# A change to a kernel

A Trainium2 kernel in raw Bass. Each change is traced through the code before it is run; then its result is given, and at the end why.

## The inputs

From the reference program:

~~~python
kernel_name = 'mk_flamingo_gated_d1_seqx_r4_635fb9'
~~~

The reference program's inputs, by name, type and shape:

~~~text
x: float32 [32, 128, 512]
ctx_512: float32 [32, 128, 128]
g_xattn: float32 [1]
g_ffn: float32 [1]
L0_xattn_Wq: float32 [2048, 512]
L0_xattn_w_kc_q: float32 [16, 128, 384]
L0_xattn_w_kc_kv: float32 [16, 128, 128]
L0_xattn_W_qr: float32 [16, 384, 64]
L0_xattn_W_kr: float32 [16, 128, 64]
L0_xattn_Wo: float32 [512, 2048]
L0_ffn_router: float32 [512, 8]
L0_ffn_w_up_gate: float32 [8, 512, 704]
L0_ffn_w_down: float32 [8, 352, 512]
L0_ffn_shared_w_up_gate: float32 [512, 2816]
L0_ffn_shared_w_down: float32 [1408, 512]
~~~

## The kernel

This version passes the check below. Parts that the changes do not touch are left out, as marked.

~~~python
from contextlib import ExitStack
import concourse.bass as bass
from concourse import mybir
F32 = mybir.dt.float32
BF16 = mybir.dt.bfloat16
I32 = mybir.dt.int32
ALU = mybir.AluOpType
ACT = mybir.ActivationFunctionType
AX = mybir.AxisListType
P = 128
NB = 32
S = 128
D = 512
KT = D // P
H = 16
R = 64
DQ = 384
NPAIR = H // 2
UPB = 4
NU = NB * UPB
NG = NB // 2
EPS = 1e-5
RSQRT_SEED = float(0x5F3759DF)
RSQRT_OPS = 17
E = 8
I = 352
CAP = 1280
J = 1408
JT = J // P
SLICE = KT * 2 * P + D
PIECE = SLICE // 2
IT = 3
IW = [P, P, I - 2 * P]
XW = KT * 2 * I + IT * D
XPIECE = XW // 4
TPX = CAP // P
NQ = E * TPX // 2
HI, LO = 0, 1
PASSES = ((HI, HI), (HI, LO), (LO, HI))
FIRST_STEP, LOOP_STEP, LOOPS, LAST_STEP = -24, 16, 5, 135
FFN_FIRST = 98
BODY = 16
def build(nc, x, kv_t, kv_n, gates, Wq, w_qk, W_qr, W_kr, w_kv, Wo_t, router, tables, ident, w_shared, w_expert,
          route_const, token_ids, out):
    ctx = ExitStack()
    with ctx:
        def sem(name):
            return ctx.enter_context(nc.semaphore(name))
        def bank(name):
            return ctx.enter_context(nc.psum_tensor(name, [P, 512], F32))
        ARENA = 52900
        arena = ctx.enter_context(nc.sbuf_tensor("arena", [P, ARENA], F32))
        taken = [0]
        def words(n):
            at = taken[0]
            taken[0] += n
            assert taken[0] <= ARENA, taken[0]
            return arena[:, at:at + n]
        def halves(region):
            return region.bitcast(BF16)
        ident_sb = words(P)
# ... lines 62 to 67 left out
        one, waited = words(1), words(16)
        zero_ids = words(E * CAP // P).bitcast(I32)
        logits = words(NB * E).rearrange("p (b e) -> p b e", e=E)
        slot_of = words(2 * NB).bitcast(I32).rearrange("p (b c) -> p b c", c=2)
        scatter_to = words(2 * NB).bitcast(I32).rearrange("p (b c) -> p b c", c=2)
        weight_of = words(2 * NB).rearrange("p (b c) -> p b c", c=2)
        bm_at = taken[0]
        B_region = words(2 * KT * H * R // 2)
        B_w = halves(B_region).rearrange("p (l t n) -> p l t n", l=2, t=KT)
        M_region = words(2 * H * D // 2)
        M_w = halves(M_region).rearrange("p (l h n) -> p l h n", l=2, h=H)
        BM_region = arena[:, bm_at:taken[0]]
        k_region = words(2 * NPAIR * 512)
        work_at = taken[0]
        Kr_w = halves(words(H * R)).rearrange("p (l n) -> p l n", l=2)
        q_region = words(2 * NPAIR * 256)
        qT = [halves(q_region[:, g * 2048:(g + 1) * 2048]).rearrange("p (l m n) -> p l m n", l=2, m=NPAIR)
              for g in range(2)]
        kblk = [halves(k_region[:, g * 4096:(g + 1) * 4096]).rearrange("p (l m b n) -> p l m b n", l=2, m=NPAIR, b=2)
                for g in range(2)]
        xT1_region = words(2 * KT * 256)
        xT1 = [halves(xT1_region[:, g * 1024:(g + 1) * 1024]).rearrange("p (l t n) -> p l t n", l=2, t=KT)
               for g in range(2)]
        kvT_region = words(2 * 256)
        kvT = [halves(kvT_region[:, g * 256:(g + 1) * 256]).rearrange("p (l n) -> p l n", l=2) for g in range(2)]
        kvN_region = words(2 * 256)
        kvN = [halves(kvN_region[:, g * 256:(g + 1) * 256]).rearrange("p (l b n) -> p l b n", l=2, b=2)
               for g in range(2)]
        kvT_raw = words(512).rearrange("p (r n) -> p r n", r=2)
        kvN_raw = words(256).rearrange("p (b n) -> p b n", b=2)
        rope_a = words(256)
        rope_b = words(256)
        prob_region = words(4 * 512)
        prob = prob_region.rearrange("p (u h n) -> p u h n", u=4, h=4)
        kr_at = taken[0]
        pT_region = words(512)
        pT = halves(pT_region).rearrange("p (l n) -> p l n", l=2)
        cT_region = words(512)
        cT = halves(cT_region).rearrange("p (l h n) -> p l h n", l=2, h=4)
        neg_max = words(16).rearrange("p (u h) -> p u h", u=4)
        den = words(16).rearrange("p (u h) -> p u h", u=4)
# ... lines 109 to 114 left out
        xT32 = words(2 * D).rearrange("p (b n) -> p b n", b=2)
        xT2 = [halves(words(D)).rearrange("p (l t n) -> p l t n", l=2, t=KT) for _ in range(2)]
        stats = words(4 * 6).rearrange("p (c n) -> p c n", c=4)
        mean = words(4)
# ... lines 119 to 127 left out
        Wq_sb = M_region.rearrange("p (h d) -> p h d", h=H)
        A_w = halves(prob_region[:, 0:H * R]).rearrange("p (l h r) -> p l h r", l=2, h=H)
        Wq_w = [halves(r).rearrange("p (l h d) -> p l h d", l=2, h=H // 2) for r in (k_region[:, 4096:], stage[:, 0:4096])]
        assert pT_region.shape == cT_region.shape
# ... lines 132 to 142 left out
        def reuse(n, r=1):
            at = used[r]
            used[r] += n
            assert used[r] <= spare[r].shape[1], (used, spare[r].shape)
            return spare[r][:, at:at + n]
# ... lines 148 to 171 left out
        rt_c = either[:, 11 * N8 + 2 * NB:11 * N8 + 3 * NB]
        score_bank = [bank("score0"), bank("score1")]
        t_bank = bank("t_bank")
        c_bank = bank("c_bank")
        o_bank = [bank("o0"), bank("o1")]
        p_bank = bank("p_bank")
        m_bank = bank("m_bank")
        ab_bank = [score_bank[0], score_bank[1], o_bank[0], o_bank[1]]
        acc_bank = [o_bank[0], o_bank[1], t_bank, c_bank]
        gate_bank = [score_bank[0], p_bank]
        up_bank = [score_bank[1], m_bank]
        xt_bank = [t_bank, c_bank]
        gu_bank = [score_bank[0], score_bank[1]]
        xd_bank = [o_bank[0], o_bank[1]]
        x1_d = nc.dram_tensor("x1_d", [NB, S, D], F32, kind="Internal").ap()
        xn2_d = nc.dram_tensor("xn2_d", [NB, S, D], F32, kind="Internal").ap()
        xT2_d = nc.dram_tensor("xT2_d", [NB, P, 2 * D], BF16, kind="Internal").ap()
        y_d = nc.dram_tensor("y_d", [8, S, D], F32, kind="Internal").ap()
        slot_token_d = nc.dram_tensor("slot_token_d", [E * CAP, 1], I32, kind="Internal").ap()
        xrow_d = nc.dram_tensor("xrow_d", [E * CAP, D], F32, kind="Internal").ap()
        const_in, table_in = sem("const_in"), sem("table_in")
        wa_in = [sem(f"wa_in{i}") for i in range(4)]
        wq_in = [sem("wq_in0"), sem("wq_in1")]
        kr_in = sem("kr_in")
        wo_in = [sem(f"wo_in{i}") for i in range(4)]
        a_mm, a_hi, a_lo, b_mm, b_hi, b_lo = sem("a_mm"), sem("a_hi"), sem("a_lo"), sem("b_mm"), sem("b_hi"), sem("b_lo")
        kr_hi, kr_lo = sem("kr_hi"), sem("kr_lo")
        wq_hi, wq_lo = sem("wq_hi"), [sem("wq_lo_even"), sem("wq_lo_odd")]
        mf_hi, mf_lo = sem("mf_hi"), sem("mf_lo")
        m_mm, m_hi, m_lo = sem("m_mm"), sem("m_hi"), sem("m_lo")
        tanh_done, kblk_zero = sem("tanh_done"), sem("kblk_zero")
        xln_in, kvt_in, kvn_in = sem("xln_in"), sem("kvt_in"), sem("kvn_in")
        xres_in = [sem("xres_in0"), sem("xres_in1")]
        x1_out = [sem("x1_out0"), sem("x1_out1")]
        xn2_out = [sem("xn2_out0"), sem("xn2_out1")]
        xT2_out = [sem("xT2_out0"), sem("xT2_out1")]
        scored, maxed, exped, inverted, normed = (sem("scored"), sem("maxed"), sem("exped"), sem("inverted"),
                                                  sem("normed"))
        pt_mm, pt_hi, pt_lo = sem("pt_mm"), sem("pt_hi"), sem("pt_lo")
        ct_mm, ct_hi, ct_lo = sem("ct_mm"), sem("ct_hi"), sem("ct_lo")
        o_mm, x1_done = sem("o_mm"), sem("x1_done")
        pr_mm, pr_hi, pr_lo = sem("pr_mm"), sem("pr_hi"), sem("pr_lo")
        ln_mm = {"l1": sem("l1_mm"), "l2": sem("l2_mm")}
        ln_up = {"l1": sem("l1_up"), "l2": sem("l2_up")}
        ln_lo = {"l1": sem("l1_lo"), "l2": sem("l2_lo")}
        lg_mm, lg_up = sem("lg_mm"), sem("lg_up")
# ... lines 218 to 239 left out
        def wait(eng, s, c, per, it):
            if it is None:
                if c > 0:
                    eng.wait_ge(s, c)
            else:
                assert c > 0
                eng.wait_ge(s, it * per + c)
        def at(c, per, it):
            return c if it is None else it * per + c
        def run_steps(eng, step, between={}):
            for k in range(-12, LOOP_STEP):
                step(k, None)
            with eng.Fori(0, LOOPS) as it:
                for k in range(LOOP_STEP, LOOP_STEP + BODY):
                    step(k, it)
            for k in range(LOOP_STEP + BODY * LOOPS, LAST_STEP + 1):
                if k in between:
                    between[k]()
                step(k, None)
        def within(i, n):
            return 0 <= i < n
        def run_shared(eng, step):
            for v in range(22, 33):
                step(v, None)
            with eng.Fori(0, 2) as it:
                for v in range(33, 55):
                    step(v, it)
            for v in range(77, 89):
                step(v, None)
        def run_experts(eng, step, after_first=None):
            step(-1, None)
            if after_first is not None:
                after_first()
            for k in range(3):
                step(k, None)
            with eng.Fori(0, 3) as it:
                for k in range(3, 13):
                    step(k, it)
            for k in range(33, NQ + 1):
                step(k, None)
        def attention_over(eng):
            for s, c in ((o_mm, NB), (x1_done, NB), (lg_mm, NB), (lg_up, NB), (xn2_ready, NB), (ln_lo["l2"], NB),
                         (ropeN_step, 6 * NG)):
                eng.wait_ge(s, c)
            for p in range(2):
                for s in (x1_out, xn2_out, xT2_out):
                    eng.wait_ge(s[p], 16 * NB // 2)
        @block.sync
        def _(sp):
# ... lines 289 to 332 left out
            def load_m(h):
                wait(sp, mf_lo, h - 3, 0, None)
                sp.dma_start(mf_ring[:, h % 4, 0:D], wo_h[h]).then_inc(wo_in[h % 4], 16)
                sp.dma_start(mf_ring[:, h % 4, D:], w_kv[h]).then_inc(wo_in[h % 4], 16)
            def load_wsh(n):
                sp.wait_ge(m_mm, H)
                wait(sp, wsh_lo, n - 2, 0, None)
                sp.dma_start(wsh_raw[:, n % 3, :], w_shared[n // 2, :, (n % 2) * PIECE:(n % 2 + 1) * PIECE])\
                    .then_inc(wsh_in[n % 3], 16)
            def load_wx(n, it):
                wait(sp, wx_lo, n - 1, 8, it)
                sp.dma_start(wx_raw[:, n % 2, :], w_x[at(n // 4, 2, it), n % 4]).then_inc(wx_in[n % 2], 16)
# ... lines 345 to 347 left out
            def load_a(c):
                heads = slice(4 * c, 4 * c + 4)
                sp.dma_start(wqk_sb[:, :, heads, :].rearrange("p t h k -> p t (h k)"), w_qk4[c]).then_inc(wa_in[c], 16)
                sp.dma_start(wqr_sb[:, :, heads, :].rearrange("p t h r -> p t (h r)"), W_qr4[c]).then_inc(wa_in[c], 16)
# ... lines 352 to 375 left out
            def first_rows():
                sp.wait_ge(scored, NU)
                sp.dma_start(xs[0], xT2_g[0]).then_inc(xs_in[0], 16)
# ... lines 379 to 398 left out
            def load_ids(e, it):
                wait(sp, xt_mm, 5 * (e - 1), 10, it)
                sp.dma_start(ids[:, e % 2, :], ids_e[at(e, 2, it)]).then_inc(ids_in[e % 2], 16)
# ... lines 402 to 426 left out
            def shared_step(v, it):
                g, m = v // JT, v % JT
                if v in (28, 32):
                    sp.wait_ge(y_out, 16 * (12 if v == 28 else 16))
                    sp.dma_start(y_sb, y_t[1] if v == 28 else x1_t[2]).then_inc(y_in, 16)
                if 24 <= v < 32:
                    t = v - 24
# ... lines 434 to 443 left out
            def store_out(t, c, it):
                wait(sp, comb_2, c + 1, 8, it)
                sp.dma_start(out[at(t, 8, it)], y_sb[:, t % 4, :]).then_inc(y_out, 16)
# ... lines 447 to 452 left out
        def _(pe):
            def step(k, it):
                m = k % 8
                u = k
                if within(u, NU):
                    b, hg = u // 4, u % 4
                    wait(pe, ct_lo, u + 1, 16, it)
                    if hg == 0:
                        wait(pe, x1_done, b - 1, 4, it)
                        if u == 0:
                            pe.wait_ge(m_lo, H)
                    n = 0
                    for h in range(4):
                        for a, w in PASSES:
                            mm = pe.matmul(o_bank[b % 2][:, :], lhsT=cT[:, a, h, :], rhs=M_w[:, w, 4 * hg + h, :],
                                           start=(hg == 0 and n == 0), stop=(hg == 3 and n == 11))
                            n += 1
                    if hg == 3:
                        mm.then_inc(o_mm, 1)
                u = k + 1
                if within(u, NU):
# ... lines 474 to 476 left out
                    if u % 8 == 0:
                        wait(pe, ropeN_step, 6 * (g + 1), 12, it)
                    for n, (a, w) in enumerate(PASSES):
                        mm = pe.matmul(c_bank[:, :], lhsT=kvN[g % 2][:, a, b % 2, :], rhs=pT[:, w, :],
                                       start=(n == 0), stop=(n == 2))
                    mm.then_inc(ct_mm, 1)
                u = k + 2
                if within(u, NU):
                    wait(pe, normed, u + 1, 16, it)
                    wait(pe, pt_lo, u, 16, it)
                    for h in range(4):
                        mm = pe.transpose(t_bank[:, h * S:(h + 1) * S], prob[:, u % 4, h, :], ident_sb)
                    mm.then_inc(pt_mm, 1)
                u = k + 4
                if within(u, NU):
                    g, b, hg = u // 8, u // 4, u % 4
                    wait(pe, exped, u - 1, 16, it)
                    wait(pe, pr_lo, 8 * g + 2 * hg + 2, 16, it)
                    for pr in range(2):
                        mp = 2 * hg + pr
                        for n, (a, w) in enumerate(PASSES):
                            mm = pe.matmul(score_bank[u % 2][:, pr * 256:(pr + 1) * 256],
                                           lhsT=qT[g % 2][:, a, mp, (b % 2) * S:(b % 2 + 1) * S],
                                           rhs=kblk[g % 2][:, w, mp, b % 2, :], start=(n == 0), stop=(n == 2))
                    mm.then_inc(scored, 1)
                q = k + 12
                if within(q, 8 * NG):
                    g, j = q // 8, q % 8
                    wait(pe, pr_lo, q, 16, it)
                    if q in (0, 4):
                        pe.wait_ge(b_lo, 4 + q)
                    if q == 1:
                        pe.wait_ge(kr_lo, 1)
                    if j == 0:
                        wait(pe, ln_lo["l1"], 2 * (g + 1), 4, it)
                    if j == 1:
                        wait(pe, ropeT_step, 5 * (g + 1), 10, it)
                    for half in range(2):
                        mp = 2 * (j // 2) + half
                        cols = slice(mp * P, (mp + 1) * P)
                        o = p_bank[:, half * 256:(half + 1) * 256]
                        if j % 2 == 0:
                            for n in range(3 * KT):
                                t, (a, w) = n // 3, PASSES[n % 3]
                                mm = pe.matmul(o, lhsT=B_w[:, a, t, cols], rhs=xT1[g % 2][:, w, t, :],
                                               start=(n == 0), stop=(n == 3 * KT - 1))
                        else:
                            for n, (a, w) in enumerate(PASSES):
                                mm = pe.matmul(o, lhsT=Kr_w[:, a, cols], rhs=kvT[g % 2][:, w, :],
                                               start=(n == 0), stop=(n == 2))
                    mm.then_inc(pr_mm, 1)
# ... lines 528 to 531 left out
            def misc_free(t1, b, bl, it):
                for s, c, top in ((ln_lo["l1"], t1, NB), (ln_up["l2"], b, NB), (lg_up, bl, NB)):
                    wait(pe, s, min(c, top) if it is None else c, 4, it)
            def misc(k, it):
                m = k % 8
# ... lines 537 to 549 left out
                if m in (6, 7):
                    b = 2 * (c - 1) + m - 6
                    if within(b, NB):
# ... lines 553 to 557 left out
                        mm.then_inc(lg_mm, 1)
            def ln_transposes(rows, done):
                for t in range(KT):
                    mm = pe.transpose(m_bank[:, t * P:(t + 1) * P], rows[:, t * P:(t + 1) * P], ident_sb)
                mm.then_inc(done, 1)
            def fuse_m(h):
                pe.wait_ge(mf_lo, h + 1)
                if h < 2:
                    pe.wait_ge(b_lo, 5 + h)
                else:
                    pe.wait_ge(m_lo, h - 1)
                for n, (a, w) in enumerate(PASSES):
                    mm = pe.matmul(o_bank[h % 2][:, :], lhsT=mf_w[:, h % 4, a, D:], rhs=mf_w[:, h % 4, w, 0:D],
                                   start=(n == 0), stop=(n == 2))
                mm.then_inc(m_mm, 1)
            for half in range(2):
                for h in range(8):
# ... lines 575 to 583 left out
            for n in range(8):
# ... lines 585 to 592 left out
                for h in range(8):
                    for i, (a, w) in enumerate(PASSES):
                        mm = pe.matmul(ab_bank[(n + 2) % 4][:, h * R:(h + 1) * R],
                                       lhsT=Wq_w[half][:, a, h, t * P:(t + 1) * P], rhs=A_w[:, w, 8 * half + h, :],
                                       start=(i == 0), stop=(i == 2))
                mm.then_inc(b_mm, 1)
            pe.wait_ge(const_in, 64)
            def gate_up(v, it, parts=(0, 1)):
# ... lines 601 to 630 left out
            def first_gate_up():
                gate_up(0, None)
            def first_down():
                pe.wait_ge(x1_done, NB)
                down(0, None)
# ... lines 636 to 638 left out
            for v in range(22):
                if v == 4:
# ... lines 641 to 643 left out
                    pe.matmul(gate_bank[0][:, N8:2 * N8], lhsT=route_sb[:, P:2 * P], rhs=mask32,
                              start=True, stop=True).then_inc(ranked, 1)
                    down(3, None)
                    pe.wait_ge(rank_up, 1)
# ... lines 648 to 654 left out
            def rest_of_tile():
                gate_up(22, None, (1,))
                pe.wait_ge(h_mul, 23)
# ... lines 658 to 693 left out
            def expert_down(q, b, it):
# ... lines 695 to 699 left out
                for j in range(IT):
                    for n, (a, w) in enumerate(PASSES):
                        col = KT * 2 * I + j * D
                        mm = pe.matmul(xd_bank[b][:, :], lhsT=hx[q % 2][0:IW[j], a, j, b * P:(b + 1) * P],
# ... lines 704 to 708 left out
            def shared_step(v, it):
                if 22 < v < 88:
                    gate_up(v, it)
                if v > 22:
                    down(v - 1, it)
            run_shared(pe, shared_step)
        @block.scalar
        def _(act):
            def step(k, it):
                m = k % 8
                u = k + 1
                if within(u, NU):
                    wait(act, ct_mm, u + 1, 16, it)
                    act.copy(cT[:, HI].rearrange("p h n -> p (h n)"), c_bank[:, :]).then_inc(ct_hi, 1)
                u = k + 2
                if within(u, NU):
                    wait(act, pt_mm, u + 1, 16, it)
                    act.copy(pT[:, HI, :], t_bank[:, :]).then_inc(pt_hi, 1)
                if k % 2 == 1:
                    upper_piece(k + 12, it)
                u = k + 4
                if within(u, NU):
                    wait(act, maxed, u + 1, 16, it)
                    for h in range(4):
                        mm = act.activation(prob[:, u % 4, h, :], score_bank[u % 2][:, h * S:(h + 1) * S], ACT.Exp,
                                            bias=neg_max[:, u % 4, h:h + 1], accum_out=den[:, u % 4, h:h + 1])
                    mm.then_inc(exped, 1)
                if k % 2 == 0:
                    upper_piece(k + 12, it)
                if -12 <= k < -4:
                    for h in (2 * (k + 12) + 4, 2 * (k + 12) + 5):
                        if h < H:
                            upper_mf(h)
                    for h in (2 * (k + 12), 2 * (k + 12) + 1):
                        act.wait_ge(m_mm, h + 1)
                        act.copy(M_w[:, HI, h, :], o_bank[h % 2][:, :]).then_inc(m_hi, 1)
                c = k // 8
                if m in (2, 3):
                    t1 = 2 * (c + 2) + m - 2
                    if within(t1, NB):
                        g = t1 // 2
                        wait(act, ln_mm["l1"], t1 + 1, 4, it)
                        act.copy(xT1[g % 2][:, HI, :, (t1 % 2) * S:(t1 % 2 + 1) * S],
                                 m_bank[:, :].rearrange("p (t n) -> p t n", t=KT)).then_inc(ln_up["l1"], 1)
                if m in (4, 5):
                    b = 2 * (c - 1) + m - 4
                    if within(b, NB):
                        wait(act, ln_mm["l2"], b + 1, 4, it)
                        wait(act, ln_lo["l2"], b - 1, 4, it)
                        wait(act, xT2_out[b % 2], 16 * (b // 2), 32, it)
                        act.copy(xT32[:, b % 2, :], m_bank[:, :])
                        act.copy(xT2[b % 2][:, HI].rearrange("p t n -> p (t n)"),
                                 m_bank[:, :]).then_inc(ln_up["l2"], 1)
                if m in (6, 7):
                    b = 2 * (c - 1) + m - 6
                    if within(b, NB):
                        wait(act, lg_mm, b + 1, 4, it)
                        act.copy(logits[:, b, :] if it is None else logits[:, bass.ds(at(b, 4, it), 1), :],
                                 m_bank[:, 0:E] if it is None else
                                 m_bank[:, 0:E].rearrange("p (o e) -> p o e", o=1)).then_inc(lg_up, 1)
                if it is None and within(k - FFN_FIRST, 12):
                    split_wsh(k - FFN_FIRST)
            def upper_mf(h):
                act.wait_ge(wo_in[h % 4], 32 * (h // 4 + 1))
                wait(act, m_mm, h - 3, 0, None)
                act.copy(mf_w[:, h % 4, HI, :], mf_ring[:, h % 4, :]).then_inc(mf_hi, 1)
            def upper_piece(q, it):
                if within(q, 8 * NG):
                    wait(act, pr_mm, q + 1, 16, it)
                    g, j = q // 8, q % 8
                    jp = slice(2 * (j // 2), 2 * (j // 2) + 2)
                    if j % 2 == 0:
                        act.copy(qT[g % 2][:, HI, jp, :],
                                 p_bank[:, :].rearrange("p (m n) -> p m n", m=2)).then_inc(pr_hi, 1)
                    else:
                        if q in (1, 9):
                            act.wait_ge(kblk_zero, 1 + q // 9)
                        for s in range(2):
                            i = act.copy(kblk[g % 2][s * R:(s + 1) * R, HI, jp, :, s * S:(s + 1) * S],
                                         p_bank[s * R:(s + 1) * R, :].rearrange("p (m b n) -> p m b n", m=2, b=2))
                        i.then_inc(pr_hi, 1)
            def split_wsh(n):
                act.wait_ge(wsh_in[n % 3], 16 * (n // 3 + 1))
                act.copy(wsh[n // 2][:, HI, (n % 2) * PIECE:(n % 2 + 1) * PIECE], wsh_raw[:, n % 3, :])\
                    .then_inc(wsh_hi, 1)
            def split_wx(n, it):
                e, r = n // 4, n % 4
                wait(act, wx_in[n % 2], 16 * (n // 2 + 1), 64, it)
                if r == 0:
                    wait(act, xd_mm, 10 * (e - 1), 20, it)
                act.copy(wx[e % 2][:, HI, r * XPIECE:(r + 1) * XPIECE], wx_raw[:, n % 2, :]).then_inc(wx_hi, 1)
            def upper_a(half):
                act.wait_ge(a_mm, half + 1)
                act.copy(A_w[:, HI, 8 * half:8 * half + 8, :].rearrange("p h r -> p (h r)"),
                         ab_bank[half][:, :]).then_inc(a_hi, 1)
            def upper_wq(h):
                if h % 8 == 0:
                    act.wait_ge(wq_in[h // 8], 16)
                act.copy(Wq_w[h // 8][:, HI, h % 8, :], Wq_sb[:, h, :]).then_inc(wq_hi, 1)
            def upper_b(n):
                act.wait_ge(b_mm, n + 1)
                act.copy(B_w[:, HI, n % KT, (n // KT) * 512:(n // KT + 1) * 512],
                         ab_bank[(n + 2) % 4][:, :]).then_inc(b_hi, 1)
            upper_a(0)
# ... lines 813 to 823 left out
            act.wait_ge(kr_in, 16)
            act.copy(Kr_w[:, HI, :], kr_stage).then_inc(kr_hi, 1)
            act.wait_ge(const_in, 64)
            act.activation(tanh_sb, gate_sb, ACT.Tanh).then_inc(tanh_done, 1)
            for n in range(4, 8):
                upper_b(n)
            def silu_step(v, it):
                wait(act, gu_mm, v + 1, 22, it)
                act.activation(silu[v % 2], gate_bank[v % 2][:, :], ACT.Silu).then_inc(silu_done, 1)
            def first_silu():
                silu_step(0, None)
# ... lines 835 to 837 left out
            for v in range(1, 22):
# ... lines 839 to 841 left out
                if v == 4:
                    act.wait_ge(ranked, 1)
                    act.copy(rt_rank, gate_bank[0][:, 0:N8])
                    act.copy(rt_count, gate_bank[0][:, N8:2 * N8]).then_inc(rank_up, 1)
                if v > 1:
                    silu_step(v, None)
# ... lines 848 to 872 left out
            def row_out(n1, it):
                wait(act, xd_mm, n1 + 1, 20, it)
                wait(act, xo_out[n1 % 4], 16 * (n1 // 4), 80, it)
                act.copy(xo[:, n1 % 4, :], xd_bank[n1 % 2][:, :]).then_inc(xo_up, 1)
            def tile_22():
                silu_step(22, None)
            run_experts(act, expert_step, tile_22)
            def shared_step(v, it):
                if 22 < v < 88:
                    silu_step(v, it)
            run_shared(act, shared_step)
        @block.vector
        def _(dve):
            def lower(dst, src, hi):
                return dve.tensor_tensor(dst, src, hi, ALU.subtract)
            def step(k, it):
# ... lines 889 to 891 left out
                def links(*which):
                    if m in (0, 1) and (within(g2, NG) or within(g1, NG)):
                        for i in which:
                            rsqrt_link(i, g2, g1, it)
                u = k + 3
                if within(u, NU):
                    wait(dve, exped, u + 1, 16, it)
                    dve.reciprocal(rden[:, u % 4, :], den[:, u % 4, :]).then_inc(inverted, 1)
                links(*((1, 2) if m == 0 else (10, 11)))
                if k % 4 == 3 and within(k // 4, NB):
                    b = k // 4
                    wait(dve, o_mm, b + 1, 4, it)
                    wait(dve, xres_in[b % 2], 16 * (b // 2 + 1), 32, it)
                    if b == 0:
                        dve.wait_ge(tanh_done, 1)
                    dve.scalar_tensor_tensor(out=x1[:, b % 2, :], in0=o_bank[b % 2][:, :], scalar=tanh_sb[:, 0:1],
                                             in1=x1[:, b % 2, :], op0=ALU.mult, op1=ALU.add).then_inc(x1_done, 1)
                u = k + 1
                if within(u, NU):
                    wait(dve, ct_hi, u + 1, 16, it)
                    lower(cT[:, LO].rearrange("p h n -> p (h n)"), c_bank[:, :],
                          cT[:, HI].rearrange("p h n -> p (h n)")).then_inc(ct_lo, 1)
                links(*((3, 4) if m == 0 else (12, 13)))
                u = k + 2
                if within(u, NU):
                    wait(dve, pt_hi, u + 1, 16, it)
                    lower(pT[:, LO, :], t_bank[:, :], pT[:, HI, :]).then_inc(pt_lo, 1)
                links(*((5,) if m == 0 else (14,)))
                u = k + 4
                if within(u, NU):
                    wait(dve, scored, u + 1, 16, it)
                    dve.tensor_reduce(neg_max[:, u % 4, :], score_bank[u % 2][:, :].rearrange("p (h n) -> p h n", h=4),
                                      AX.X, ALU.max, negate=True).then_inc(maxed, 1)
                links(*((6, 7) if m == 0 else (15, 16)))
                q = k + 12
                if within(q, 8 * NG):
                    wait(dve, pr_hi, q + 1, 16, it)
                    g, j = q // 8, q % 8
                    jp = slice(2 * (j // 2), 2 * (j // 2) + 2)
                    if j % 2 == 0:
                        lower(qT[g % 2][:, LO, jp, :], p_bank[:, :].rearrange("p (m n) -> p m n", m=2),
                              qT[g % 2][:, HI, jp, :]).then_inc(pr_lo, 1)
                    else:
                        for s in range(2):
                            rows, cols = slice(s * R, (s + 1) * R), slice(s * S, (s + 1) * S)
                            i = lower(kblk[g % 2][rows, LO, jp, :, cols],
                                      p_bank[rows, :].rearrange("p (m b n) -> p m b n", m=2, b=2),
                                      kblk[g % 2][rows, HI, jp, :, cols])
                        i.then_inc(pr_lo, 1)
                if m in (2, 3):
                    t1 = 2 * (c + 2) + m - 2
                    if within(t1, NB):
                        wait(dve, ln_up["l1"], t1 + 1, 4, it)
                        dst = xT1[(t1 // 2) % 2][:, :, :, (t1 % 2) * S:(t1 % 2 + 1) * S]
                        lower(dst[:, LO], m_bank[:, :].rearrange("p (t n) -> p t n", t=KT),
                              dst[:, HI]).then_inc(ln_lo["l1"], 1)
                links(*((8, 9) if m == 0 else (17,)))
                if m == 1:
                    norms(g2, g1, it)
                if -12 <= k < -4:
                    for h in (2 * (k + 12), 2 * (k + 12) + 1):
                        dve.wait_ge(m_hi, h + 1)
                        lower(M_w[:, LO, h, :], o_bank[h % 2][:, :], M_w[:, HI, h, :]).then_inc(m_lo, 1)
                if k % 4 == 3 and within(k // 4, NB):
                    b = k // 4
# ... lines 957 to 963 left out
            def rsqrt_link(i, g2, g1, it):
                has2, has1 = within(g2, NG), within(g1, NG)
                cols = slice(0 if has2 else 2, 4 if has1 else 2)
                v, y, n = var_eps[:, cols], rstd[:, cols], newton[:, cols]
                m_e, m_o, q_e, q_o = (stats[:, cols, f] for f in (1, 4, 2, 5))
                mu, dif = mean[:, cols], mean_dif[:, cols]
                if i == 1:
                    if has2:
# ... lines 972 to 997 left out
                else:
                    ins = dve.tensor_tensor(y, y, n, ALU.mult)
                ins.then_inc(rsqrt_step, 1)
            def norms(g2, g1, it):
                if within(g2, NG) or within(g1, NG):
# ... lines 1003 to 1015 left out
            def lower_a(half):
                dve.wait_ge(a_hi, half + 1)
                lower(A_w[:, LO, 8 * half:8 * half + 8, :].rearrange("p h r -> p (h r)"), ab_bank[half][:, :],
                      A_w[:, HI, 8 * half:8 * half + 8, :].rearrange("p h r -> p (h r)")).then_inc(a_lo, 1)
            def lower_wq(h):
                dve.wait_ge(wq_hi, h + 1)
                lower(Wq_w[h // 8][:, LO, h % 8, :], Wq_sb[:, h, :], Wq_w[h // 8][:, HI, h % 8, :])\
                    .then_inc(wq_lo[0], 1)
            def lower_b(n):
                dve.wait_ge(b_hi, n + 1)
                cols = slice((n // KT) * 512, (n // KT + 1) * 512)
                lower(B_w[:, LO, n % KT, cols], ab_bank[(n + 2) % 4][:, :], B_w[:, HI, n % KT, cols]).then_inc(b_lo, 1)
            for k in range(FIRST_STEP, -14):
                step(k, None)
# ... lines 1030 to 1038 left out
            dve.wait_ge(kr_hi, 1)
            lower(Kr_w[:, LO, :], kr_stage, Kr_w[:, HI, :]).then_inc(kr_lo, 1)
            for n in range(4, 8):
                lower_b(n)
            run_steps(dve, step)
            def hidden(v, it):
                wait(dve, silu_done, v + 1, 22, it)
                dve.tensor_tensor(h32[v % 2], silu[v % 2], up_bank[v % 2][:, :], ALU.mult).then_inc(h_mul, 1)
                wait(dve, h_mul, v + 1, 22, it)
                dve.tensor_copy(hsh[v % 2][:, HI, :], h32[v % 2]).then_inc(h_hi, 1)
                wait(dve, h_hi, v + 1, 22, it)
                lower(hsh[v % 2][:, LO, :], h32[v % 2], hsh[v % 2][:, HI, :]).then_inc(h_lo, 1)
            def add_shared(g, it):
                if g < 7:
                    wait(dve, acc_mm, g + 1, 2, it)
                wait(dve, y_in, 16 * (g + 1 if it is None and g < 2 else g + 3), 32, it)
                for t in range(4):
                    if g == 7:
                        dve.wait_ge(comb_2, 28 + t + 1)
                        dve.wait_ge(acc_mm, 8 + t)
                    dve.scalar_tensor_tensor(out=y_sb[:, t, :], in0=acc_bank[t][:, :], scalar=tanh_sb[:, 1:2],
                                             in1=y_sb[:, t, :], op0=ALU.mult, op1=ALU.add).then_inc(y_done, 1)
# ... lines 1061 to 1073 left out
            links = [0]
            def link(ins):
                links[0] += 1
                ins.then_inc(route_step, 1)
                dve.wait_ge(route_step, links[0])
            def tiles(v):
                return v.unsqueeze(2).broadcast_to([P, NB, E])
            def per(v):
                return v.rearrange("p (b e) -> p b e", e=E)
# ... lines 1083 to 1130 left out
            for v in range(2, 22):
                hidden(v, None)
                if v < 7:
                    for n in (8 + 2 * v, 9 + 2 * v):
                        dve.wait_ge(wsh_hi, n + 1)
                        cols = slice((n % 2) * PIECE, (n % 2 + 1) * PIECE)
                        lower(wsh[n // 2][:, LO, cols], wsh_raw[:, n % 3, :],
                              wsh[n // 2][:, HI, cols]).then_inc(wsh_lo, 1)
                if v == 5:
                    place()
# ... lines 1141 to 1147 left out
            def expert_step(k, it):
                for j in range(IT):
                    if within(k, NQ):
# ... lines 1151 to 1153 left out
                        dve.tensor_tensor(h32[n1 % 2][rows, 0:256], silu[n1 % 2][rows, 0:256],
                                          gu_bank[n1 % 2][rows, 256:512], ALU.mult).then_inc(xmul, 1)
                        wait(dve, xmul, n1 + 1, 30, it)
                        dve.tensor_copy(hx[k % 2][rows, HI, j, :], h32[n1 % 2][rows, 0:256]).then_inc(xhh, 1)
                        wait(dve, xhh, n1 + 1, 30, it)
                        lower(hx[k % 2][rows, LO, j, :], h32[n1 % 2][rows, 0:256],
                              hx[k % 2][rows, HI, j, :]).then_inc(xhl, 1)
                    if j == 0 and within(k + 1, NQ):
                        q = k + 1
                        for i in range(2):
                            wait(dve, xt_hi, 2 * q + i + 1, 20, it)
                            lower(xgT[q % 2][:, LO, 2 * i:2 * i + 2, :].rearrange("p t n -> p (t n)"),
                                  xt_bank[i][:, :],
                                  xgT[q % 2][:, HI, 2 * i:2 * i + 2, :].rearrange("p t n -> p (t n)"))\
                                .then_inc(xt_lo, 1)
            def tile_22():
                hidden(22, None)
                dve.wait_ge(h_lo, 23)
            run_experts(dve, expert_step, tile_22)
            def shared_step(v, it):
                g, m = v // JT, v % JT
                if 22 < v < 88:
                    hidden(v, it)
                if m == 0 and g > 2:
                    add_shared(g - 1, it)
                if v >= 84 and v < 88:
                    add_experts(28 + v - 84, None)
                if 24 <= v < 32:
                    add_experts(v - 24, None)
                if v >= 34 and 1 <= m <= 4:
                    add_experts(4 * (g - 1) + m - 1, it)
            run_shared(dve, shared_step)
        @block.gpsimd
        def _(pool):
            tab = table_sb.rearrange("p (i n) -> p i n", i=4)
            def both(t):
                return tab[:, t, :].unsqueeze(1).broadcast_to([P, 2, P])
            def step(k, it):
                m = k % 8
                c = k // 8
                if -12 <= k < -6:
                    lower_mf(2 * (k + 12) + 4)
                    lower_mf(2 * (k + 12) + 5)
                u = k + 3
                if within(u, NU):
                    wait(pool, inverted, u + 1, 16, it)
                    pool.tensor_tensor(prob[:, u % 4], prob[:, u % 4],
                                       rden[:, u % 4, :].unsqueeze(2).broadcast_to([P, 4, S]),
                                       ALU.mult).then_inc(normed, 1)
                if m in (4, 5):
                    b = 2 * (c - 1) + m - 4
                    if within(b, NB):
                        wait(pool, ln_up["l2"], b + 1, 4, it)
                        pool.tensor_tensor(xT2[b % 2][:, LO].rearrange("p t n -> p (t n)"), xT32[:, b % 2, :],
                                           xT2[b % 2][:, HI].rearrange("p t n -> p (t n)"),
                                           ALU.subtract).then_inc(ln_lo["l2"], 1)
                if m == 0 and within(c + 2, NG):
                    g = c + 2
                    raw = kvT_raw.rearrange("p r (b n) -> p r b n", b=2)
                    a, b = (r.rearrange("p (b n) -> p b n", b=2) for r in (rope_a, rope_b))
                    base = 5 * g
                    def link(ins, i):
                        ins.then_inc(ropeT_step, 1)
                        wait(pool, ropeT_step, base + i, 10, it)
                    wait(pool, kvt_in, 16 * (g + 1), 32, it)
# ... lines 1219 to 1223 left out
                    link(pool.tensor_tensor(a, a, b, ALU.add), 4)
                    link(pool.tensor_tensor(kvT[g % 2][:, LO, :], rope_a, kvT[g % 2][:, HI, :], ALU.subtract), 5)
                if m == 4 and within((k + 4) // 8, NG):
                    g = (k + 4) // 8
                    a, b = (r.rearrange("p (b n) -> p b n", b=2) for r in (rope_a, rope_b))
                    base = 6 * g
                    def link(ins, i):
                        ins.then_inc(ropeN_step, 1)
                        wait(pool, ropeN_step, base + i, 12, it)
                    wait(pool, kvn_in, 16 * (g + 1), 32, it)
# ... lines 1234 to 1241 left out
                    link(pool.tensor_tensor(a, a, b, ALU.add), 5)
                    link(pool.tensor_tensor(kvN[g % 2][:, LO], a, kvN[g % 2][:, HI], ALU.subtract), 6)
                if it is None and within(k - FFN_FIRST, 12):
                    lower_wsh(k - FFN_FIRST)
            def lower_mf(h):
                pool.wait_ge(mf_hi, h + 1)
                pool.tensor_tensor(mf_w[:, h % 4, LO, :], mf_ring[:, h % 4, :], mf_w[:, h % 4, HI, :],
                                   ALU.subtract).then_inc(mf_lo, 1)
            def lower_wsh(n):
                pool.wait_ge(wsh_hi, n + 1)
                cols = slice((n % 2) * PIECE, (n % 2 + 1) * PIECE)
                pool.tensor_tensor(wsh[n // 2][:, LO, cols], wsh_raw[:, n % 3, :], wsh[n // 2][:, HI, cols],
                                   ALU.subtract).then_inc(wsh_lo, 1)
            pool.memset(zero_ids, 0).then_inc(zeroed, 1)
            pool.memset(one, 1.0).then_inc(zeroed, 1)
            pool.memset(k_region[:, 0:4096], 0.0).then_inc(kblk_zero, 1)
            pool.wait_ge(zeroed, 2)
            pool.wait_ge(table_in, 32)
            for k in range(FIRST_STEP, -12):
                step(k, None)
            for h in range(1, H, 2):
                pool.wait_ge(wq_hi, h + 1)
                pool.tensor_tensor(Wq_w[h // 8][:, LO, h % 8, :], Wq_sb[:, h, :], Wq_w[h // 8][:, HI, h % 8, :],
                                   ALU.subtract).then_inc(wq_lo[1], 1)
            for h in range(4):
                lower_mf(h)
            pool.wait_ge(b_mm, 4)
            pool.memset(k_region[:, 4096:8192], 0.0).then_inc(kblk_zero, 1)
            pool.wait_ge(const_in, 64)
            run_steps(pool, step)
            def wait_first(s, c, per, it, i):
                wait(pool, s, c, per, it)
                if it is not None:
                    pool.tensor_tensor(waited[:, i:i + 1], one, one, ALU.add)
            attention_over(pool)
            pool.wait_ge(routed, 2)
            pool.wait_ge(ids_zero, 16)
            for b in range(NB):
                for c in range(2):
                    pool.indirect_dma_start(
                        out=slot_token_d, out_offset=bass.IndirectOffsetOnAxis(ap=scatter_to[:, b, c:c + 1], axis=0),
                        in_=token_sb[:, b:b + 1], in_offset=None, bounds_check=E * CAP - 1,
                        oob_is_err=False).then_inc(scattered, 16)
            def lower_wx(n, it):
                e, cols = n // 4, slice((n % 4) * XPIECE, (n % 4 + 1) * XPIECE)
                wait(pool, wx_hi, n + 1, 8, it)
                pool.tensor_tensor(wx[e % 2][:, LO, cols], wx_raw[:, n % 2, :], wx[e % 2][:, HI, cols],
                                   ALU.subtract).then_inc(wx_lo, 1)
            for n in range(4):
                lower_wx(n, None)
            xn2_rows = xn2_d.rearrange("b s d -> (b s) d")
            def gather(q, it):
                e = q // 5
                if q % 5 == 0:
                    wait_first(ids_in[e % 2], 16 * (e // 2 + 1), 16, it, 10 + e % 2)
                wait_first(xt_mm, q - 1, 10, it, q % 10)
                for b in range(2):
                    i = 2 * (q % 5) + b
                    pool.indirect_dma_start(
                        out=xg[q % 2][:, b, :], out_offset=None, in_=xn2_rows,
                        in_offset=bass.IndirectOffsetOnAxis(ap=ids[:, e % 2, i:i + 1], axis=0))\
                        .then_inc(xg_in[q % 2], 16)
            def expert_step(k, it):
                if k == -1:
                    gather(0, None)
                e = (k + 4) // 5
                if 1 <= e < E and (k + 4) % 5 < 4:
                    lower_wx(4 * e + (k + 4) % 5, it)
                if within(k + 2, NQ):
                    gather(k + 2, it)
            run_experts(pool, expert_step)
            def gather_rows(s, it):
                wait_first(comb_2, 4 * s, 8, it, 12 + s % 2)
                cols = at(4 * s, 8, it)
                src = lambda v: (v[:, cols:cols + 4, :] if it is None else v[:, bass.ds(cols, 4), :])
                pool.tensor_copy(weight_now.rearrange("p (b c) -> p b c", c=2), src(weight_of))
                pool.tensor_copy(slot_now.rearrange("p (b c) -> p b c", c=2), src(slot_of)).then_inc(now_done, 1)
                wait_first(now_done, s + 1, 2, it, 14 + s % 2)
                for i in range(8):
                    pool.indirect_dma_start(out=r_sb[:, i, :], out_offset=None, in_=xrow_d,
                                            in_offset=bass.IndirectOffsetOnAxis(ap=slot_now[:, i:i + 1], axis=0))\
                        .then_inc(r_in, 16)
            def shared_step(v, it):
                g, m = v // JT, v % JT
                if v in (22, 28):
                    gather_rows(0 if v == 22 else 1, None)
                if v == 32:
                    gather_rows(2, None)
                if v >= 34 and m == 5 and g < 8:
                    gather_rows(g, it)
# ... lines 1332 to 1336 left out
def kernel(**inputs):
# ... lines 1338 to 1376 left out
    args = [nc.dram_tensor(k, a.shape, mybir.dt.from_np(a.dtype), kind="ExternalInput").ap()
            for k, a in arrays.items()]
    out = nc.dram_tensor("result", (NB, S, D), F32, kind="ExternalOutput").ap()
# ... lines 1380 to 1383 left out
~~~

## The check

Each version is built for the chip and then run in the instruction-level simulator with its race detector on. The run must end, and the outputs must be finite and agree with the reference within bounds. A version can fail by a data race, a semaphore race, a deadlock, NaN or inf, wrong values, a read of memory that it has not written, or a refusal by the build. The simulator fills memory that was never written with NaN and refuses most reads of bytes that still belong to an earlier tile.

## Change 1, to the kernel above

~~~diff
--- before.py
+++ after.py
@@ -81,10 +81,13 @@
         work_at = taken[0]
         Kr_w = halves(words(H * R)).rearrange("p (l n) -> p l n", l=2)
         q_region = words(2 * NPAIR * 256)
-        qT = [halves(q_region[:, g * 2048:(g + 1) * 2048]).rearrange("p (l m n) -> p l m n", l=2, m=NPAIR)
+        qT = [halves(q_region[:, g * 2048:(g + 1) * 2048]).rearrange("p (s m n) -> p s m n", s=2, m=NPAIR)
               for g in range(2)]
-        kblk = [halves(k_region[:, g * 4096:(g + 1) * 4096]).rearrange("p (l m b n) -> p l m b n", l=2, m=NPAIR, b=2)
+        k_up = [halves(k_region[:, g * 4096:g * 4096 + 2048]).rearrange("p (s m n) -> p s m n", s=2, m=NPAIR)
                 for g in range(2)]
+        k_low_region = [k_region[:, g * 4096 + 2048:(g + 1) * 4096] for g in range(2)]
+        k_low = [halves(r).rearrange("p (s m n) -> p s m n", s=2, m=NPAIR) for r in k_low_region]
+        own = [slice(0, R), slice(R, 2 * R)]
         xT1_region = words(2 * KT * 256)
         xT1 = [halves(xT1_region[:, g * 1024:(g + 1) * 1024]).rearrange("p (l t n) -> p l t n", l=2, t=KT)
                for g in range(2)]
@@ -199,7 +202,7 @@
         wq_hi, wq_lo = sem("wq_hi"), [sem("wq_lo_even"), sem("wq_lo_odd")]
         mf_hi, mf_lo = sem("mf_hi"), sem("mf_lo")
         m_mm, m_hi, m_lo = sem("m_mm"), sem("m_hi"), sem("m_lo")
-        tanh_done, kblk_zero = sem("tanh_done"), sem("kblk_zero")
+        tanh_done, k_zero = sem("tanh_done"), sem("k_zero")
         xln_in, kvt_in, kvn_in = sem("xln_in"), sem("kvt_in"), sem("kvn_in")
         xres_in = [sem("xres_in0"), sem("xres_in1")]
         x1_out = [sem("x1_out0"), sem("x1_out1")]
@@ -492,12 +495,14 @@
                     g, b, hg = u // 8, u // 4, u % 4
                     wait(pe, exped, u - 1, 16, it)
                     wait(pe, pr_lo, 8 * g + 2 * hg + 2, 16, it)
-                    for pr in range(2):
-                        mp = 2 * hg + pr
-                        for n, (a, w) in enumerate(PASSES):
-                            mm = pe.matmul(score_bank[u % 2][:, pr * 256:(pr + 1) * 256],
-                                           lhsT=qT[g % 2][:, a, mp, (b % 2) * S:(b % 2 + 1) * S],
-                                           rhs=kblk[g % 2][:, w, mp, b % 2, :], start=(n == 0), stop=(n == 2))
+                    n = slice((b % 2) * S, (b % 2 + 1) * S)
+                    for h in range(4):
+                        mp, s = 2 * hg + h // 2, h % 2
+                        o = score_bank[u % 2][:, h * S:(h + 1) * S]
+                        pe.matmul(o, lhsT=qT[g % 2][:, s, mp, n], rhs=k_up[g % 2][:, s, mp, n],
+                                  start=True, stop=False)
+                        mm = pe.matmul(o, lhsT=qT[g % 2][:, s, mp, n], rhs=k_low[g % 2][:, s, mp, n],
+                                       start=False, stop=True)
                     mm.then_inc(scored, 1)
                 q = k + 12
                 if within(q, 8 * NG):
@@ -736,12 +741,12 @@
                 if k % 2 == 0:
                     upper_piece(k + 12, it)
                 if -12 <= k < -4:
+                    for h in (2 * (k + 12), 2 * (k + 12) + 1):
+                        act.wait_ge(m_mm, h + 1)
+                        act.copy(M_w[:, HI, h, :], o_bank[h % 2][:, :]).then_inc(m_hi, 1)
                     for h in (2 * (k + 12) + 4, 2 * (k + 12) + 5):
                         if h < H:
                             upper_mf(h)
-                    for h in (2 * (k + 12), 2 * (k + 12) + 1):
-                        act.wait_ge(m_mm, h + 1)
-                        act.copy(M_w[:, HI, h, :], o_bank[h % 2][:, :]).then_inc(m_hi, 1)
                 c = k // 8
                 if m in (2, 3):
                     t1 = 2 * (c + 2) + m - 2
@@ -777,16 +782,14 @@
                     wait(act, pr_mm, q + 1, 16, it)
                     g, j = q // 8, q % 8
                     jp = slice(2 * (j // 2), 2 * (j // 2) + 2)
-                    if j % 2 == 0:
-                        act.copy(qT[g % 2][:, HI, jp, :],
-                                 p_bank[:, :].rearrange("p (m n) -> p m n", m=2)).then_inc(pr_hi, 1)
-                    else:
-                        if q in (1, 9):
-                            act.wait_ge(kblk_zero, 1 + q // 9)
-                        for s in range(2):
-                            i = act.copy(kblk[g % 2][s * R:(s + 1) * R, HI, jp, :, s * S:(s + 1) * S],
-                                         p_bank[s * R:(s + 1) * R, :].rearrange("p (m b n) -> p m b n", m=2, b=2))
-                        i.then_inc(pr_hi, 1)
+                    for s in range(2):
+                        src = p_bank[own[s], :].rearrange("p (m n) -> p m n", m=2)
+                        if j % 2 == 0:
+                            ins = act.copy(qT[g % 2][own[s], s, jp, :], src)
+                        else:
+                            act.copy(k_up[g % 2][own[s], s, jp, :], src)
+                            ins = act.copy(k_up[g % 2][own[1 - s], s, jp, :], src)
+                    ins.then_inc(pr_hi, 1)
             def split_wsh(n):
                 act.wait_ge(wsh_in[n % 3], 16 * (n // 3 + 1))
                 act.copy(wsh[n // 2][:, HI, (n % 2) * PIECE:(n % 2 + 1) * PIECE], wsh_raw[:, n % 3, :])\
@@ -926,18 +929,17 @@
                 q = k + 12
                 if within(q, 8 * NG):
                     wait(dve, pr_hi, q + 1, 16, it)
+                    if q in (1, 9):
+                        dve.wait_ge(k_zero, 1 + q // 9)
                     g, j = q // 8, q % 8
                     jp = slice(2 * (j // 2), 2 * (j // 2) + 2)
-                    if j % 2 == 0:
-                        lower(qT[g % 2][:, LO, jp, :], p_bank[:, :].rearrange("p (m n) -> p m n", m=2),
-                              qT[g % 2][:, HI, jp, :]).then_inc(pr_lo, 1)
-                    else:
-                        for s in range(2):
-                            rows, cols = slice(s * R, (s + 1) * R), slice(s * S, (s + 1) * S)
-                            i = lower(kblk[g % 2][rows, LO, jp, :, cols],
-                                      p_bank[rows, :].rearrange("p (m b n) -> p m b n", m=2, b=2),
-                                      kblk[g % 2][rows, HI, jp, :, cols])
-                        i.then_inc(pr_lo, 1)
+                    for s in range(2):
+                        src = p_bank[own[s], :].rearrange("p (m n) -> p m n", m=2)
+                        if j % 2 == 0:
+                            ins = lower(qT[g % 2][own[1 - s], s, jp, :], src, qT[g % 2][own[s], s, jp, :])
+                        else:
+                            ins = lower(k_low[g % 2][own[s], s, jp, :], src, k_up[g % 2][own[s], s, jp, :])
+                    ins.then_inc(pr_lo, 1)
                 if m in (2, 3):
                     t1 = 2 * (c + 2) + m - 2
                     if within(t1, NB):
@@ -1194,6 +1196,9 @@
                 if -12 <= k < -6:
                     lower_mf(2 * (k + 12) + 4)
                     lower_mf(2 * (k + 12) + 5)
+                if k == -6:
+                    pool.wait_ge(b_mm, 4)
+                    pool.memset(k_low_region[1], 0.0).then_inc(k_zero, 1)
                 u = k + 3
                 if within(u, NU):
                     wait(pool, inverted, u + 1, 16, it)
@@ -1254,7 +1259,7 @@
                                    ALU.subtract).then_inc(wsh_lo, 1)
             pool.memset(zero_ids, 0).then_inc(zeroed, 1)
             pool.memset(one, 1.0).then_inc(zeroed, 1)
-            pool.memset(k_region[:, 0:4096], 0.0).then_inc(kblk_zero, 1)
+            pool.memset(k_low_region[0], 0.0).then_inc(k_zero, 1)
             pool.wait_ge(zeroed, 2)
             pool.wait_ge(table_in, 32)
             for k in range(FIRST_STEP, -12):
@@ -1265,8 +1270,6 @@
                                    ALU.subtract).then_inc(wq_lo[1], 1)
             for h in range(4):
                 lower_mf(h)
-            pool.wait_ge(b_mm, 4)
-            pool.memset(k_region[:, 4096:8192], 0.0).then_inc(kblk_zero, 1)
             pool.wait_ge(const_in, 64)
             run_steps(pool, step)
             def wait_first(s, c, per, it, i):
~~~

### Trace

1. Hunks in order.
- a. `qT` index `l` becomes `s`. `kblk` gives way to `k_up` (words 0..2047 of each 4096-word half of `k_region`) and `k_low` (words 2048..4095). `own` = partitions 0-63 and 64-127.
- b. `kblk_zero` is renamed `k_zero`.
- c. PE scores: four groups of two matmuls, 128 columns each, in `score_bank[u % 2]`.
- d. ACT, k = -12..-5: the `M_w` copies now precede `upper_mf`.
- e. ACT `upper_piece`: 64-partition copies from `p_bank` into `qT` and `k_up`, one across partitions; the `kblk_zero` wait is removed.
- f. DVE: `k_zero` wait at q = 1, 9; `lower` into `qT[own[1 - s]]` and `k_low[own[s]]`.
- g. Pool: memset of `k_low_region[1]` at k = -6 behind `b_mm >= 4`.
- h. Pool: the first memset covers `k_low_region[0]` only.
- i. Pool: the prologue wait on `b_mm` and the second memset are removed.

2. Shapes. 2048 words = 4096 bf16 = s 2 × m 8 × n 256, for all three views. A source is [64, 2, 256], each destination [64, 2, 256]. The matmul has lhsT [128, 128], rhs [128, 128], output 128 columns. No space is added.

3. Arithmetic, head s of pair mp. `p_bank[own[s]]` holds head s. `qT[:, s]` holds q_hi on `own[s]` and q_lo on `own[1 - s]`. `k_up[:, s]` holds k_hi on both halves, so the first matmul gives hi·hi + lo·hi. `k_low[:, s]` holds k_lo on `own[s]` and zeros elsewhere, so the second adds hi·lo. These are the three `PASSES`. Column block h has mp = 2hg + h//2, s = h%2, matching the old order pr·256 + s·128. The old p_bank columns were (m, b, n), so n = (b%2)·128.. picks the same batch.

4. Does a later `start=True` spoil an earlier group in the bank? The Trainium skill, "PSUM — Partial Sum Buffer", states that the first matmul clears the bank's bits and not its data, and that matmuls start and complete in program order. Each group h is closed by `start=False, stop=True` before h+1 starts, so no two groups are open together.

5. Who writes every byte first? `qT` and `k_up`: s = 0, 1 on both halves, jp over j//2 = 0..3, which is complete. `k_low[own[1 - s], s]` is written by the memsets alone, and nothing overwrites it in the printed attention steps. PE reads behind `pr_lo >= 8g + 2hg + 2`: u = 0 needs q = 0, 1; u = 8 needs q up to 9; u = 127 needs 128. DVE at q = 1 waited `k_zero >= 1`, at q = 9 `k_zero >= 2`, so the zeros precede both the DVE writes and the PE reads. q = 9 is k = -3, outside the `Fori`. Both increments come from memsets on one engine.

6. The removed ACT wait. `Wq_w[0]` is `k_region[:, 4096:]`, which now aliases `k_up[1]` and `k_low[1]`. Is ACT's write of `k_up[1]` at q = 9 ordered after the reads of `Wq_w[0]`? It waits `pr_mm >= 10`; PE at q = 4 waited `b_lo >= 8`, which follows `b_hi` and `b_mm` = 8, so all those matmuls have completed. The Pool and DVE reads of `Wq_w` HI (`wq_lo`) precede them through waits in lines 585-592, left out. The memset touches words 6144..8191, `k_up[1]` words 4096..6143: disjoint. The memset keeps `b_mm >= 4`. `k_up[0]` needs no zeros now.

7. Deadlock from the moved memset? Pool reaches k = -6 after `lower_mf(15)` at k = -7, needing `mf_hi >= 16`, given by ACT at k = -7. DVE needs `k_zero = 2` at k = -3. ACT's steps up to -7 depend on PE q ≤ 5 and `m_mm`, those on DVE steps up to -7; none needs DVE at k = -3. There is no cycle through `k_zero`.

8. The ACT reorder. At k = -12 ACT waits `m_mm >= 1, 2`; `fuse_m(0), (1)` need `mf_lo` 1, 2, from `upper_mf(0..3)`, which no printed step issues and which must sit in lines 813-823, left out, since Pool's prologue `lower_mf(0..3)` needs them. At k = -11 the copies need `m_mm >= 4`: `fuse_m(2), (3)` need `mf_lo` 4 and `m_lo` 1, 2, given by DVE at k = -12 after `m_hi` 2. At k = -10 `fuse_m(4), (5)` need `upper_mf(4), (5)` from k = -12, issued. `upper_mf(h)` waits `m_mm >= h - 3`, at k = -12 values 1 and 2, already met. `wo_in` needs `mf_lo >= h - 3`, earlier heads only. The waits are the same and `m_hi` comes earlier in each step. PE's placement of `fuse_m` is left out; the old order required `m_mm` 2 inside step -12 too, before `mf_hi` could matter less strictly, so one new requirement remains: `fuse_m(2j), (2j+1)` must not wait on `mf_hi` of step j, and they need only indices below 2j + 2.

9. Reuse across groups. ACT writes `qT[g % 2]`, `k_up[g % 2]` behind `pr_mm >= q + 1`; the score matmuls of group g-2 (last at k = 8g - 13) stand before q = 8g (k = 8g - 12) on PE and complete in order. `p_bank` is rewritten behind `pr_lo >= q`. With two DVE instructions on q pieces, `pr_lo` sits on the last; the same holds for `pr_hi` with two or four copies. ACT's and DVE's queues are strict FIFO, and DVE reads `p_bank` only after `pr_hi`, so the bank has one user at a time. Neighbouring writes are disjoint in (partition half, s). DVE s = 0 writes `qT[64:128, 0]`, s = 1 reads `qT[64:128, 1]`: different bytes.

10. Operand legality. `lower(qT[own[1 - s]], src, qT[own[s]])` has one PSUM input and one SBUF input, both starting at partition 64s, output at 64(1-s). The Trainium skill, "VectorE: DVE Perf Modes", limits the build's refusal to SBUF inputs with different starts, and its held rule treats input and output start quadrants separately; only one SBUF input exists here. `act.copy(k_up[own[1 - s]], src)` moves 64 partitions between starts 0 and 64, each a quadrant boundary, through dim 0 of each operand. Whether ScalarE accepts a different output start, the Trainium skill does not say.

11. Weighing. Values, initialisation, semaphore counts and ordering all close, in steps 6 and 8 partly on lines left out. The riskiest new ordering is the write of `k_up[1]` over `Wq_w[0]` without a zero wait, closed by `pe.wait_ge(b_lo, 4 + q)` and the `pr_mm` wait. The open point is a build refusal of the cross-partition copies, which nothing printed establishes. The version is expected to pass.

Verdict before the run: it passes the check (chance of passing: 77 in 100).

### Result

The version passed the check.

## Why change 1 passed

A near version failed with a data race:

~~~text
PsumBankConflict: PSUM bank conflict (core 0): PE WRITE(score0) and the earlier PE WRITE(score0) both use PSUM bank 0, partitions 0-31, and nothing orders them: the earlier instruction is PE instruction #426 and engine PE is only synchronized with PE instructions through #408. PSUM collision: two Tensor Engine matmuls from different row tiles (stationary operands at SBUF partitions 0 and 64, tiling mode 64x128) write the same PSUM bank quadrant (partitions 0-127 and 0-127) without ordering. The PE array runs different row tiles of one tiling mode concurrently; on trn2 this is NRT error 1004 (PSUM_COLLISION) at 4 or more fp32 columns per matmul and silently wrong sums at 1-2 columns.
[cut]
~~~

From that version to this one (the hunks that bear on the fault; one other is left out):

~~~diff
--- before.py
+++ after.py
@@ -86,6 +86,6 @@
         k_up = [halves(k_region[:, g * 4096:g * 4096 + 2048]).rearrange("p (s m n) -> p s m n", s=2, m=NPAIR)
                 for g in range(2)]
-        k_low = [halves(k_region[:, g * 4096 + 2048:g * 4096 + 3072]).rearrange("p (m n) -> p m n", m=NPAIR)
-                 for g in range(2)]
+        k_low_region = [k_region[:, g * 4096 + 2048:(g + 1) * 4096] for g in range(2)]
+        k_low = [halves(r).rearrange("p (s m n) -> p s m n", s=2, m=NPAIR) for r in k_low_region]
         own = [slice(0, R), slice(R, 2 * R)]
         xT1_region = words(2 * KT * 256)
@@ -502,5 +502,5 @@
                         pe.matmul(o, lhsT=qT[g % 2][:, s, mp, n], rhs=k_up[g % 2][:, s, mp, n],
                                   start=True, stop=False)
-                        mm = pe.matmul(o, lhsT=qT[g % 2][own[s], s, mp, n], rhs=k_low[g % 2][own[s], mp, n],
+                        mm = pe.matmul(o, lhsT=qT[g % 2][:, s, mp, n], rhs=k_low[g % 2][:, s, mp, n],
                                        start=False, stop=True)
                     mm.then_inc(scored, 1)
@@ -930,4 +930,6 @@
                 if within(q, 8 * NG):
                     wait(dve, pr_hi, q + 1, 16, it)
+                    if q in (1, 9):
+                        dve.wait_ge(k_zero, 1 + q // 9)
                     g, j = q // 8, q % 8
                     jp = slice(2 * (j // 2), 2 * (j // 2) + 2)
@@ -937,5 +939,5 @@
                             ins = lower(qT[g % 2][own[1 - s], s, jp, :], src, qT[g % 2][own[s], s, jp, :])
                         else:
-                            ins = lower(k_low[g % 2][own[s], jp, :], src, k_up[g % 2][own[s], s, jp, :])
+                            ins = lower(k_low[g % 2][own[s], s, jp, :], src, k_up[g % 2][own[s], s, jp, :])
                     ins.then_inc(pr_lo, 1)
                 if m in (2, 3):
@@ -1195,4 +1197,7 @@
                     lower_mf(2 * (k + 12) + 4)
                     lower_mf(2 * (k + 12) + 5)
+                if k == -6:
+                    pool.wait_ge(b_mm, 4)
+                    pool.memset(k_low_region[1], 0.0).then_inc(k_zero, 1)
                 u = k + 3
                 if within(u, NU):
@@ -1255,4 +1260,5 @@
             pool.memset(zero_ids, 0).then_inc(zeroed, 1)
             pool.memset(one, 1.0).then_inc(zeroed, 1)
+            pool.memset(k_low_region[0], 0.0).then_inc(k_zero, 1)
             pool.wait_ge(zeroed, 2)
             pool.wait_ge(table_in, 32)
~~~

The weak spot is the second score matmul, the q_hi·k_lo term, which has only 64 useful contraction rows. The line that keeps it right is `lhsT=qT[g % 2][:, s, mp, n], rhs=k_low[g % 2][:, s, mp, n]`: both operands span all 128 partitions, so the eight matmuls of a unit use the whole array and none is a row tile.

The near version sliced both operands with `own[s]`. With `s = h % 2` they started alternately at partitions 0 and 64, and all wrote `score_bank[u % 2]` with no wait between them. The message names this: score0, stationary operands at partitions 0 and 64, tiling mode 64x128. The pair is likely the second matmuls of two neighbouring heads.

The rule comes from the message, and the Trainium skill, "PSUM — Partial Sum Buffer", agrees: different row tiles of one tiling mode may not write one bank × quadrant without synchronisation, here even at disjoint columns.

Full width brings q_lo on `own[1 - s]` into the product, so `k_low` gained an `s` index and its other half must be zero. The two memsets of `k_low_region` supply the zeros, and `dve.wait_ge(k_zero, 1 + q // 9)` puts them ahead of the DVE writes and, through `pr_lo`, ahead of the PE reads. A chip run of either version: not run.

The trace in hindsight. Steps 2, 3 and 5 decided it: operands of [128, 128], the three products, and zeros ordered by `k_zero`. The trace never named the row-tile rule. Step 4 closed only the accumulation bits, with "matmuls start and complete in program order"; that order also holds for the near version's sliced matmuls and does not prevent their bank conflict. Step 6 (the `wq_lo` waits) and step 8 (`upper_mf(0..3)`, the placement of `fuse_m`) rested on left-out lines. The pass settles step 10's doubt for the build and the simulator: the copies between partition starts 0 and 64 are accepted. It settles nothing about the chip.

To carry over. When a change regroups matmuls that write one PSUM bank × quadrant, check the partition range of each stationary operand: 64-row slices starting at 0 and 64 are different row tiles and, in one tiling mode, need separate banks, or a wait or an explicit drain between them. If the operands are widened to 128 rows instead, check who zeroes the unused half and what orders that before the first read.
